# A change to a kernel

A Trainium2 kernel in raw Bass. Each change is traced through the code before it is run; then its result is given, and at the end why.

## The inputs

From the reference program:

~~~python
kernel_name = 'mk_audio_tower_d2_tok_audfeat1024_r4_10583d'
~~~

The reference program's inputs, by name, type and shape:

~~~text
x: float32 [64, 64, 256]
L0_tok_W1: float32 [1024, 256]
L0_tok_b1: float32 [256]
L0_tok_W2: float32 [256, 256]
L0_tok_b2: float32 [256]
L0_attn_w_q: float32 [256, 256]
L0_attn_w_k: float32 [256, 256]
L0_attn_w_v: float32 [256, 256]
L0_attn_w_o: float32 [256, 256]
L0_ffn_w_gate: float32 [256, 8]
L0_ffn_w_expert: float32 [256, 256]
L0_ffn_b_expert: float32 [256]
L1_attn_phazor_real: float32 [256]
L1_attn_phazor_imag: float32 [256]
L1_attn_phazor_init_real: float32 [256]
L1_attn_phazor_init_imag: float32 [256]
L1_attn_last_conv_real: float32 [256]
L1_attn_last_conv_imag: float32 [256]
L1_ffn_Wg: float32 [256, 8]
L1_ffn_W1: float32 [8, 256, 512]
L1_ffn_W2: float32 [8, 256, 512]
L1_ffn_W3: float32 [8, 512, 256]
~~~

## The kernel

This version passes the check below. Parts that the changes do not touch are left out, as marked.

~~~python
from contextlib import ExitStack
import concourse.bass as bass
from concourse import mybir
F32 = mybir.dt.float32
BF16 = mybir.dt.bfloat16
I32 = mybir.dt.int32
ALU = mybir.AluOpType
ACT = mybir.ActivationFunctionType
AX = mybir.AxisListType.X
def audio_tower_kernel(
    nc, x, W1, b1, W2, b2, w_q, w_k, w_v, w_o, w_gate, w_expert, b_expert,
    ph_re, ph_im, pi_re, pi_im, lc_re, lc_im, Wg, M1, M2, M3, out,
):
    P = 128
    B, V, T_IN = x.shape
    DM = W1.shape[1]
    CH = DM // P
    STRIDE = 8
    L = T_IN // STRIDE
    NTOK = B * L
    TILES = NTOK // P
    TS = 4
    STEPS = TILES // TS
    SB = B // STEPS
    SN = TS * P
    BT = P // L
# ... lines 27 to 46 left out
    assert L == 32 and BT == TS and HD == 16 and STEPS == 4 and SLOTS % 2 == 1 and FULL % 2 == 1
# ... lines 48 to 52 left out
    with ExitStack() as ctx:
# ... lines 54 to 90 left out
        H = sb("H", [P, TILES, DM])
# ... lines 92 to 111 left out
        VX_W = BT * TS * NH * VW
# ... lines 113 to 118 left out
        Vx = part(M1s, 0, BT * TS * NH * VW).rearrange("p (b t h n) -> p b t h n", b=BT, t=TS, h=NH)
# ... lines 120 to 190 left out
        psum = ctx.enter_context(nc.psum_tensor("psum", [P, 8, 512], F32))
        bank = [psum[:, i, :] for i in range(8)]
# ... lines 193 to 208 left out
        v_chain, v_ask, v_batch_in, v_xq_rows, v_batch_att, v_oq_rows = (
            sem(n) for n in "v_chain v_ask v_batch_in v_xq_rows v_batch_att v_oq_rows".split())
# ... lines 211 to 221 left out
        p_abs_sum, p_ternaryT, p_layer1, p_layer2, p_batch_in, p_xqT = (
            sem(n) for n in "p_abs_sum p_ternaryT p_layer1 p_layer2 p_batch_in p_xqT".split())
# ... lines 224 to 231 left out
        a_norm3, a_norm4, a_ternaryT, a_pad, a_hidden, a_xqT = (
            sem(n) for n in "a_norm3 a_norm4 a_ternaryT a_pad a_hidden a_xqT".split())
# ... lines 234 to 245 left out
        def done(slot, lag):
            return max(0, min(STEPS, slot - lag + 1))
        def together_of(i):
            return i - (D_LAG - B_LAG) + 1
        def step_of(slot, lag):
            i = slot - lag
            return i if 0 <= i < STEPS else None
        LAGS = range(6)
# ... lines 254 to 256 left out
        def _(sp):
# ... lines 258 to 283 left out
            for i in range(STEPS):
                sp.wait_ge(a_qkv, TS * (i + 1))
                if i > 0:
                    sp.wait_ge(p_values, BT * i)
                for b in range(BT):
# ... lines 289 to 298 left out
            sp.wait_ge(p_values, BT * STEPS)
            sp.wait_ge(p_layer2, TS * STEPS)
            sp.dma_start(M1s[:], M1.rearrange("e (c p) h -> p e c h", p=P)).then_inc(d_moe, 16)
            for i in range(STEPS):
# ... lines 303 to 305 left out
                sp.dma_start(acc_tiles[:, TS * i:TS * (i + 1), :], H[:, TS * i:TS * (i + 1), :]).then_inc(d_acc[i], 16)
# ... lines 307 to 312 left out
        def _(pool):
# ... lines 314 to 330 left out
            gp.affine_select(out=bm, in_=bm, compare_op=ALU.is_ge, fill=0.0, base=0,
                             pattern=[[-L, BT], [0, L]], channel_multiplier=1).then_inc(g_const, 1)
            pool.wait_ge(g_const, 17)
            gp.affine_select(out=bm, in_=bm, compare_op=ALU.is_ge, fill=0.0, base=L - 1,
                             pattern=[[L, BT], [0, L]], channel_multiplier=-1).then_inc(g_const, 1)
# ... lines 336 to 366 left out
            for slot in range(SLOTS_OF_STEPS):
                iA, iB, iC, iD, iN, iS = (step_of(slot, lag) for lag in LAGS)
                if iA == 0:
# ... lines 370 to 378 left out
                if iD is not None:
# ... lines 380 to 385 left out
                if iN is not None:
                    wait(pool, a_norm3, TS * iN)
# ... lines 388 to 390 left out
                if iD is not None:
# ... lines 392 to 465 left out
        def _(act):
            a = nc.scalar
            def pad(i):
                act.wait_ge((d_x0, d_x1)[i % 2], 32 * (i // 2 + 1))
                a.activation(xin[64:128, i % 2, :, T_IN - STRIDE:T_IN],
                             xin[64:128, i % 2, :, T_IN - STRIDE - 1:T_IN - STRIDE].to_broadcast([64, SB, STRIDE]),
                             ACT.Copy).then_inc(a_pad, 1)
            def sort_x(i):
                act.wait_ge(a_pad, i + 1)
                if i == 0:
                    for r in range(RH):
                        a.activation(xr[:, 0, r], xin_r[:, 0, r], ACT.Copy).then_inc(a_plane, 1)
                    return
                wait(act, p_layer1, CH * (i - 1))
                a.activation(xr[:, i % 2, 0:RH], xin_r[:, i % 2, 0:RH], ACT.Copy).then_inc(a_sorted, 1)
            for n, v in enumerate((ph_re, ph_im, pi_re, pi_im, lc_re, lc_im)):
                act.dma_start(vec[:, n, :], v.rearrange("(c p) -> p c", p=P),
                              allow_slow_non_contiguous=True).then_inc(d_vec, 16)
            act.dma_start(b1c[:], b1.rearrange("(c p) -> p c", p=P), allow_slow_non_contiguous=True).then_inc(d_b, 16)
            act.dma_start(biases[:, 0, :], b2.partition_broadcast(P)).then_inc(d_b, 16)
            act.dma_start(biases[:, 1, :], b_expert.partition_broadcast(P)).then_inc(d_b, 16)
            pad(0)
            sort_x(0)
            act.wait_ge(v_exp, 1)
            a.activation(sv[:, 4, :], sv[:, 5, :], ACT.Exp, scale=-1.0).then_inc(a_decay, 1)
            act.wait_ge(d_b, 48)
            def exps(i, batches):
                for b in batches:
                    act.wait_ge(v_less_max, BT * i + b + 1)
                    a.activation(Eb[:, b % 2], Eb[:, b % 2], ACT.Exp).then_inc(a_exp, 1)
            def gate_exp(i):
                act.wait_ge(v_gate_in, i + 1)
                a.activation(r0[:, 3], r0[:, 2], ACT.Exp).then_inc(a_gate, 1)
            def norm(S, i, rows, ready, signal):
                act.wait_ge(ready, i + 1)
                for t in range(TS):
                    a.activation(rows[:, t, :], H[:, TS * i + t, :], ACT.Identity, bias=S["am"][:, t:t + 1],
                                 scale=S["rstd"][:, t:t + 1]).then_inc(signal, 1)
            def att_columns(i):
                act.wait_ge(p_oqT, i + 1)
                wait(act, p_proj, TS * i)
                a.activation(oqT[:].rearrange("p c n -> p (c n)"), bank[3].bitcast(BF16), ACT.Copy).then_inc(a_oqT, 1)
            def norm2_columns(i):
                act.wait_ge(p_norm2T, i + 1)
                a.activation(xT.rearrange("p c n -> p (c n)"), banks(0), ACT.Copy).then_inc(a_norm2T, 1)
            def expert_rows(i):
                wait(act, v_ffn_added, i)
                for t in range(TS):
                    act.wait_ge(p_expert, TS * i + t + 1)
                    a.activation(EO[:, t, :], bank[6 + t % 2][:, 0:DE], ACT.Copy).then_inc(a_expert, 1)
            for slot in range(SLOTS_OF_STEPS):
                iA, iB, iC, iD, iN, iS = (step_of(slot, lag) for lag in LAGS)
                together = iB is not None and iD is not None
                def hidden(c):
                    act.wait_ge(p_layer1, CH * iA + c + 1)
                    wait(act, p_layer2, TS * iA)
                    a.activation(h1T[:, c, :], bank[6 + c], ACT.Relu, bias=b1c[:, c:c + 1]).then_inc(a_hidden, 1)
                if iA is not None:
                    if iA + 1 < STEPS:
                        pad(iA + 1)
                    hidden(0)
                    if iA == 0:
                        hidden(1)
                    if iA + 1 < STEPS:
                        sort_x(iA + 1)
                if iN is not None:
                    gate_exp(iN)
                if together:
                    act.wait_ge(v_norm1_in, together_of(iB))
                    wait(act, p_expert, TS * done(slot - 1, D_LAG))
                    wait(act, v_xq_rows, iB)
                    for t in range(TS):
                        r = a.activation(x1[:, t, :], H[:, TS * iB + t, :], ACT.Identity, bias=nm1[:, t:t + 1],
                                         scale=SB1["rstd"][:, t:t + 1])
                    r.then_inc(a_norm1, 1)
                    act.wait_ge(v_att_scale, together_of(iB))
                    for t in range(TS):
                        r = a.activation(O[iD % 2][:, t, :], O[iD % 2][:, t, :], ACT.Copy, bias=MAGIC,
                                         scale=SD["s"][:, t:t + 1])
# ... lines 545 to 563 stand in the diff
                        a.activation(WT[:, c].rearrange("p w d -> p (w d)"), bank[4 + c].bitcast(BF16), ACT.Copy
                                     ).then_inc(a_ternaryT, 1)
                if iD is not None:
                    att_columns(iD)
                if iB is not None:
# ... lines 569 to 574 stand in the diff
                    wait(act, d_vp, 16 * BT * TS * iB)
                    if iB == 0:
                        act.wait_ge(g_const, 19)
                    for t in range(TS):
                        act.wait_ge(p_qkv, TS * iB + t + 1)
                        qk = bank[(3, 5)[t % 2]]
                        a.activation(qtok[:, t, :], qk[:, 0:DM], ACT.Copy, scale=SB1["sw"][:, 0, t:t + 1])
                        a.activation(ktok[:, 0, DM * t:DM * (t + 1)], qk[:, DM:2 * DM], ACT.Copy,
                                     scale=SB1["sw"][:, 1, t:t + 1])
# ... lines 584 to 590 stand in the diff
                    norm(SE, iN, N3, v_norm3_in, a_norm3)
                    act.wait_ge(p_norm3T, iN + 1)
                    wait(act, v_state_re, iN)
                    wait(act, g_input_im, iN)
                    a.activation(xT3, banks(0), ACT.Copy).then_inc(a_norm3T, 1)
                if iD is not None:
                    wait(act, v_xq_rows, done(slot, B_LAG))
                    norm2_columns(iD)
                if iD is not None:
                    if iD == 0:
                        act.wait_ge(d_zero, 16)
                    expert_rows(iD)
                if iB is not None:
                    act.wait_ge(v_qk, iB + 1)
                    kT = ktok[:, 1, :].rearrange("p (t n k) -> p t n k", t=TS, n=DBLK)
                    for h in range(2):
                        r = a.activation(KT[:, :, :, 32 * h:32 * (h + 1)], kT, ACT.Copy, scale=head_mask[:, h:h + 1])
                    r.then_inc(a_k_masked, 1)
            def norm4_columns(i):
                act.wait_ge(p_norm4T, i + 1)
                wait(act, p_logits, i)
                a.activation(x4T[i].rearrange("p c n -> p (c n)"), banks(0), ACT.Copy).then_inc(a_norm4T, 1)
            def table_rows(n):
                act.wait_ge(v_hot, n + 1)
                a.activation(tables[n][:, :, :, 1, :], in_slot[n], ACT.Copy, scale=row_p[:, 0:1]).then_inc(a_part, 1)
            def gap_exp(n, ts):
                act.wait_ge(v_logit_gap, n)
                a.activation(rs[:, 4, ts], rs[:, 3, ts], ACT.Exp).then_inc(a_pair_gate, 1)
            gate_exp(2)
            act.wait_ge(v_probsT, BT * STEPS)
            norm(SR, 0, X4[0], v_norm4_in, a_norm4)
            act.wait_ge(d_vp, 16 * BT * TS * STEPS)
            norm4_columns(0)
            att_columns(STEPS - 1)
            act.wait_ge(p_values, BT * STEPS)
            norm(SR, 1, X4[1], v_norm4_in, a_norm4)
            norm4_columns(1)
            act.wait_ge(p_scores, BT * STEPS)
            norm(SE, 2, N3_of[2], v_norm3_in, a_norm3)
            act.wait_ge(p_norm3T, 3)
            act.wait_ge(v_state_re, 2)
            act.wait_ge(g_input_im, 2)
            a.activation(xT3, banks(4), ACT.Copy).then_inc(a_norm3T, 1)
            norm2_columns(STEPS - 1)
            gap_exp(1, slice(0, EARLY))
            expert_rows(STEPS - 1)
            table_rows(0)
            gate_exp(3)
            a.activation(silu_ready[:], row_p[:], ACT.Silu)
            def last_norm3():
                act.wait_ge(d_xs[0], 16)
                norm(SE, 3, N3_of[3], v_norm3_in, a_norm3)
            def last_norm3_columns():
                act.wait_ge(p_norm3T, STEPS)
                act.wait_ge(v_columns_read, 1)
                for c in range(CH):
                    r = a.activation(xT3[:, SN * c:SN * (c + 1)], bank[(1, 7)[c]], ACT.Copy)
                r.then_inc(a_norm3T, 1)
            def late_norm4(i):
                wait(act, p_logits, i)
                norm(SR, i, X4[i], v_norm4_in, a_norm4)
            def late_norm4_columns(i):
                act.wait_ge(p_norm4T, i + 1)
                act.wait_ge(p_logits, i)
                for c in range(CH):
                    r = a.activation(x4T[i][:, c, :], bank[(1, 7)[c]], ACT.Copy)
                r.then_inc(a_norm4T, 1)
            def slot_rows(j, u):
                act.wait_ge(p_slotT, j + 1)
                a.activation(xrT[:, u].rearrange("p c n -> p (c n)"), bank[0][:, 0:DM], ACT.Copy).then_inc(a_slotT, 1)
            def slot_silu(j, u):
                act.wait_ge(p_up_h, j + 1)
                a.activation(sil[:, u, :], bank[2], ACT.Silu).then_inc(a_silu, 1)
            def slot_act(j, u):
                act.wait_ge(p_actT, j + 1)
                a.activation(actT[:, u].rearrange("p c n -> p (c n)"), bank[4 + u], ACT.Copy).then_inc(a_actT, 1)
            def slot_out(j):
                act.wait_ge(p_down, j + 1)
                if j == 0:
# ... lines 670 to 709 left out
        def _(dve):
# ... lines 711 to 723 left out
            def sort_x(i):
                dve.wait_ge(a_pad, i + 1)
                if i == 0:
                    for r in range(RH, STRIDE):
                        v.tensor_copy(xr[:, 0, r], xin_r[:, 0, r]).then_inc(v_plane, 1)
                    return
                wait(dve, p_layer1, CH * (i - 1))
                v.tensor_copy(xr[:, i % 2, RH:STRIDE], xin_r[:, i % 2, RH:STRIDE]).then_inc(v_sorted, 1)
            sort_x(0)
# ... lines 733 to 793 left out
            def ssm_tables():
                answered()
                ln(v.memset(CT[:, :, 0:1], 1.0))
                ln(v.memset(ST[:, :, 0:1], 0.0))
                ln(v.tensor_tensor(CT[:, :, 1:2], one(t[12]), one(t[3]), ALU.mult))
                ln(v.tensor_tensor(ST[:, :, 1:2], one(t[13]), one(t[3]), ALU.mult))
                own()
                n = 1
                while n < L:
                    cn = CT[:, :, n:n + 1].to_broadcast([P, CH, n])
                    sn = ST[:, :, n:n + 1].to_broadcast([P, CH, n])
                    q = [tmpT[:, k, :, 0:n] for k in range(4)]
                    ln(v.tensor_tensor(q[0], CT[:, :, 1:n + 1], cn, ALU.mult))
                    ln(v.tensor_tensor(q[1], ST[:, :, 1:n + 1], sn, ALU.mult))
                    ln(v.tensor_tensor(q[2], CT[:, :, 1:n + 1], sn, ALU.mult))
                    ln(v.tensor_tensor(q[3], ST[:, :, 1:n + 1], cn, ALU.mult))
                    own()
                    ln(v.tensor_tensor(CT[:, :, n + 1:2 * n + 1], q[0], q[1], ALU.subtract))
                    ln(v.tensor_tensor(ST[:, :, n + 1:2 * n + 1], q[2], q[3], ALU.add))
                    own()
                    n *= 2
                q = [tmpT[:, k] for k in range(4)]
                bc = lambda k: one(vec[:, k, :]).to_broadcast([P, CH, L])
                ln(v.tensor_tensor(q[0], CT[:, :, 0:L], bc(2), ALU.mult))
                ln(v.tensor_tensor(q[1], ST[:, :, 0:L], bc(3), ALU.mult))
                ln(v.tensor_tensor(q[2], CT[:, :, 0:L], bc(3), ALU.mult))
                ln(v.tensor_tensor(q[3], ST[:, :, 0:L], bc(2), ALU.mult))
                own()
                ln(v.tensor_tensor(Wr[:], q[0], q[1], ALU.add))
                ln(v.tensor_tensor(Wi[:], q[3], q[2], ALU.subtract))
                own()
                c1, s1 = CT[:, :, 1:2], ST[:, :, 1:2]
                ln(v.tensor_tensor(one(t[14]), one(vec[:, 4, :]), c1, ALU.mult))
                ln(v.tensor_tensor(one(t[15]), one(vec[:, 5, :]), s1, ALU.mult))
                ln(v.tensor_tensor(one(t[16]), one(vec[:, 4, :]), s1, ALU.mult))
                ln(v.tensor_tensor(one(t[17]), one(vec[:, 5, :]), c1, ALU.mult))
                own()
                ln(v.tensor_tensor(t[14], t[14], t[15], ALU.subtract))
                ln(v.tensor_tensor(t[16], t[16], t[17], ALU.add))
                own()
                dve.wait_ge(a_decay, 1)
                ln(v.tensor_tensor(t[18], t[14], t[4], ALU.mult))
                ln(v.scalar_tensor_tensor(t[19], t[16], -1.0, t[4], ALU.mult, ALU.mult))
# ... lines 837 to 862 left out
            def minus_max(i, b):
                m = mx[:, b % 2, :]
                s_ = bank[b % 2].rearrange("p (h k) -> p h k", k=32)
                dve.wait_ge(p_scores, BT * i + b + 1)
                ln(v.tensor_reduce(m, s_, AX, ALU.max))
                own()
                wait(dve, v_probsT, BT * i + b - 1)
                v.tensor_tensor(Eb[:, b % 2], s_, m.rearrange("p (h a) -> p h a", a=1).to_broadcast([P, NH, 32]),
                                ALU.subtract).then_inc(v_less_max, 1)
            def turn(i, b):
                dve.wait_ge(a_exp, BT * i + b + 1)
                wait(dve, p_values, BT * i + b - 1)
# ... lines 875 to 897 left out
            def expert_added(i, z):
# ... lines 899 to 911 left out
                for t_ in range(TS):
                    n = TS * i + t_
                    r = v.scalar_tensor_tensor(H[:, n, :], EO[:, t_, 0:DM], rg[:, 5, t_:t_ + 1], H[:, n, :],
# ... lines 915 to 917 left out
                norm_stats(SE, lambda t_: H[:, TS * i + t_, :])
# ... lines 919 to 951 left out
            def ssm_added(i, S, rows):
                dve.wait_ge(p_ssm_rows, i + 1)
                hh = H[:, TS * i:TS * (i + 1), :].rearrange("p t d -> p (t d)")
# ... lines 955 to 960 left out
                norm_stats(S, lambda t_: H[:, TS * i + t_, :])
# ... lines 962 to 988 left out
            def att_added(i):
                for t_ in range(TS):
                    dve.wait_ge(p_proj, TS * i + 2 * (t_ // 2) + 2)
                    hrow = H[:, TS * i + t_, :]
                    ln(v.scalar_tensor_tensor(hrow, bank[6 + t_ // 2][:, DM * (t_ % 2):DM * (t_ % 2 + 1)],
                                              SD["sw"][:, 0, t_:t_ + 1], hrow, ALU.mult, ALU.add))
                own()
                v.engine_nop().then_inc(v_att_added, 1)
                norm_stats(SD, lambda t_: H[:, TS * i + t_, :])
                ask_rstd(SD)
            def att_norm2(i):
                answered()
                for t_ in range(TS):
                    r = v.tensor_scalar(O[i % 2][:, t_, :], H[:, TS * i + t_, :], SD["mv"][:, t_, 0:1],
                                        SD["rstd"][:, t_:t_ + 1], ALU.subtract, ALU.mult)
                r.then_inc(v_norm2, 1)
            for slot in range(SLOTS_OF_STEPS):
                iA, iB, iC, iD, iN, iS = (step_of(slot, lag) for lag in LAGS)
                if iD is not None:
                    Oi = O[iD % 2]
                    att_stats(iD)
                if iB is not None:
                    i = iB
                    dve.wait_ge(a_embed, i + 1)
                    norm_stats(SB1, lambda t_: H[:, TS * i + t_, :])
                    ask_rstd(SB1)
                    def batch_var(later=0):
                        answered(later)
                        ln(v.tensor_tensor(SB1["bs"][:, 1, :], SB1["mv"][:, :, 1], SB1["rstd"][:], ALU.mult))
                        own()
                        v.tensor_tensor(SB1["bs"][:, 0, :], SB1["bs"][:, 1, :], SB1["rstd"][:], ALU.mult
                                        ).then_inc(v_batch_in, 1)
                if iN is not None:
                    if iN == 0:
                        dve.wait_ge(g_const, 24)
                    top_expert(iN)
                together = iB is not None and iD is not None
                if iD is not None:
                    att_center(iD)
                    if iB is not None:
                        batch_var(later=1)
                        v.scalar_tensor_tensor(nm1[:], SB1["mv"][:, :, 0], -1.0, SB1["rstd"][:], ALU.mult, ALU.mult
                                               ).then_inc(v_norm1_in, 1)
                    own()
                    scales(SD, Oi[:], [(3, 1.0)])
                    if together:
                        v.engine_nop().then_inc(v_att_scale, 1)
                    else:
                        att_quant(iD)
                elif iB is not None:
                    batch_var()
                if iC is not None:
                    minus_max(iC, 0)
                    minus_max(iC, 1)
                if iB is not None:
                    if not together:
                        mean, r_ = SB1["mv"][:, :, 0], SB1["rstd"]
                        for t_ in range(TS):
                            ln(v.tensor_scalar(x1[:, t_, :], H[:, TS * iB + t_, :], mean[:, t_:t_ + 1],
                                               r_[:, t_:t_ + 1], ALU.subtract, ALU.mult))
                    dve.wait_ge(p_batch_in, iB + 1)
                    ask(v.tensor_scalar(SB1["bve"][:], bank[2][:, 0:TS], EPS, None, ALU.add))
                    wait(dve, a_qkv, TS * iB)
                    if together:
                        dve.wait_ge(a_norm1, together_of(iB))
                    own()
                    scales(SB1, x1[:], [(0, HD ** -0.5), (1, 1.0), (2, 1.0)])
                    if not together:
                        for t_ in range(TS):
                            ln(v.tensor_scalar(x1[:, t_, :], x1[:, t_, :], SB1["s"][:, t_:t_ + 1], MAGIC,
                                               ALU.mult, ALU.add))
                        own()
                    v.engine_nop().then_inc(v_scales, 1)
                if together:
                    dve.wait_ge(a_att_quant, together_of(iB))
                    wait(dve, p_oqT, iD)
                    v.tensor_scalar(oq[:], Oi[:], MAGIC, 127.0, ALU.subtract, ALU.min).then_inc(v_oq_rows, 1)
                    dve.wait_ge(a_in_quant, together_of(iB))
# ... lines 1067 to 1076 stand in the diff
                    if iS == 0:
                        dve.wait_ge(a_k_masked, STEPS)
                        dve.wait_ge(g_decay, 1 + CH)
                    state_re(iS)
                if iC is not None:
                    turn(iC, 0)
# ... lines 1083 to 1088 stand in the diff
                if iD is not None:
                    att_added(iD)
                if iS is not None:
                    state_im(iS)
                if iC is not None:
                    turn(iC, 2)
                    turn(iC, 3)
                if iD is not None:
                    att_norm2(iD)
                if iB is not None:
                    dve.wait_ge(a_qkv, TS * (iB + 1))
                    wait(dve, p_scores, BT * iB)
                    wait(dve, a_k_masked, iB)
                    if iB == 0:
                        dve.wait_ge(p_ternaryT, CH)
                    v.transpose(QT[:].rearrange("p t n k -> p (t n k)"), qtok[:].rearrange("p t d -> p (t d)"))
                    v.transpose(ktok[:, 1, :], ktok[:, 0, :]).then_inc(v_qk, 1)
                if iC == STEPS - 1:
                    state_turn(0)
                    state_re(1)
                if iC is not None:
                    dve.wait_ge(p_values, BT * (iC + 1))
                    wait(dve, p_norm2T, iC - 1)
                    HB = NH // 4
                    rows = [bank[2 + k][:, 0:HB * TS * VW].rearrange("p (h t n) -> p h t n", h=HB, t=TS)
                            for k in range(4)]
                    recs = [rec[:, :, HB * k:HB * (k + 1)].rearrange("p t (h a) -> p h t a", a=1) for k in range(4)]
                    for k in range(4):
                        ln(v.reciprocal(recs[k], rows[k][:, :, :, HD:VW]))
                    own()
                    for k in range(4):
                        ln(v.tensor_tensor(O[iC % 2][:, :, HB * HD * k:HB * HD * (k + 1)].rearrange("p t (h d) -> p h t d", d=HD),
                                           rows[k][:, :, :, 0:HD], recs[k].to_broadcast([P, HB, TS, HD]), ALU.mult))
                    own()
                    v.engine_nop().then_inc(v_att_rows, 1)
            eb = lambda a_, n_: a_.rearrange("p (a e) -> p a e", a=1).to_broadcast([P, n_, E])
            kt = lambda a_, n_: a_.rearrange("p k (t a) -> p k t a", a=1).to_broadcast([P, 2, a_.shape[2], n_])
            place, slot_in, row_of = (slot_of[:, n] for n in range(3))
            count, F, F_end, F_off, F_at, F_lim = (tb[:, n, :] for n in range(6))
            blocks, used, rest, R_end, R_off, R_at, R_lim, left, W_lim, last_at, F_new, F_skip = (
                tb[:, n, :] for n in range(6, 18))
            def top_two(lo, n, z):
                ts = slice(lo, lo + n)
                here = lg[:, ts, :]
                ln(v.tensor_copy(here, z[:, 0:n * E].rearrange("p (t e) -> p t e", e=E)))
                own()
                best(here, rs[:, 0, ts], rs[:, 1, ts], ra[:, 0, ts], ra[:, 2, ts], ra[:, 3, ts])
                ln(v.scalar_tensor_tensor(ra[:, 4, ts], ra[:, 0, ts], -1e30, here, ALU.mult, ALU.add))
                own()
                best(ra[:, 4, ts], rs[:, 2, ts], rs[:, 1, ts], ra[:, 1, ts], ra[:, 2, ts], ra[:, 3, ts])
                v.tensor_tensor(mask2[:, ts, :], ra[:, 0, ts], ra[:, 1, ts], ALU.add).then_inc(v_mask2, 1)
                v.tensor_tensor(rs[:, 3, ts], rs[:, 2, ts], rs[:, 0, ts], ALU.subtract).then_inc(v_logit_gap, 1)
            def ranks(lo, n, z):
                ln(v.tensor_copy(ra[:, 7, lo:lo + n, :], z[:, 0:n * E].rearrange("p (t e) -> p t e", e=E)))
                own()
            def whole(out, counts, half):
                ln(v.tensor_scalar(out, counts, half, 1.0 / P, ALU.add, ALU.mult))
                own()
                ln(v.tensor_scalar(out, out, MAGIC, None, ALU.add))
                own()
                ln(v.tensor_scalar(out, out, MAGIC, None, ALU.subtract))
                own()
            def full_blocks(counts):
                whole(F, counts, -(P - 1) / 2)
                ln(v.tensor_tensor_scan(F_end, ones_e[:], F, 0.0, ALU.mult, ALU.add))
                ln(v.tensor_scalar(F_lim, F, float(P), None, ALU.mult))
                own()
                ln(v.tensor_tensor(F_off, F_end, F, ALU.subtract))
                own()
                ln(v.tensor_scalar(F_at, F_off, float(P), -1.0, ALU.mult, ALU.add))
                own()
            def used_blocks():
                ln(v.tensor_scalar(left, F_off, -1.0, float(FULL_EARLY), ALU.mult, ALU.add))
                own()
                ln(v.tensor_tensor(used, left, F, ALU.min))
                own()
                ln(v.tensor_scalar(used, used, 0.0, None, ALU.max))
                own()
                ln(v.tensor_scalar(R_lim, used, float(P), None, ALU.mult))
# ... lines 1168 to 1439 left out
        def _(pe):
            mm = nc.tensor.matmul
            tr = nc.tensor.transpose
            def layer1(i, slot, c):
# ... lines 1444 to 1448 left out
                wait(pe, a_expert, TS * done(slot - 1, D_LAG))
# ... lines 1450 to 1462 left out
            def layer2(i):
                pe.wait_ge(a_hidden, CH * (i + 1))
                if i == 0:
                    pe.wait_ge(d_w2, 16)
                    pe.wait_ge(v_biases, 1)
                for t in range(TS):
                    z = bank[6 + t // 2][:, DM * (t % 2):DM * (t % 2 + 1)]
                    for c in range(CH):
                        mm(z, h1T[:, c, P * t:P * (t + 1)], W2s[:, c, :], start=(c == 0), stop=False)
                    mm(z, ones_b[:], bias3[:, 0, :], start=False, stop=True).then_inc(p_layer2, 1)
            def scores(i, slot, batches):
                pe.wait_ge(a_k_masked, i + 1)
                wait(pe, a_norm2T, done(slot - 1, D_LAG))
                wait(pe, a_norm3T, done(slot - 1, N_LAG))
                for b in batches:
                    wait(pe, v_less_max, BT * i + b - 1)
                    for n in range(DBLK):
                        for t in range(TS):
                            last = mm(bank[b % 2][32 * t:32 * t + 32, 64 * n:64 * n + 64],
                                      QT[32 * b:32 * b + 32, t, n, :], KT[32 * b:32 * b + 32, t, n, :],
                                      start=True, stop=True)
                    last.then_inc(p_scores, 1)
            def values(i, slot, batches):
                pe.wait_ge(d_vp, 16 * BT * TS * (i + 1))
                wait(pe, a_qkv, TS * done(slot, B_LAG))
                pe.wait_ge(v_probsT, BT * i + batches[-1] + 1)
# ... lines 1489 to 1506 left out
                last.then_inc(p_norm3T, 1)
            def norm4_columns(i, z):
                for t in range(TS):
                    pe.wait_ge(a_norm4, TS * i + t + 1)
                    for c in range(CH):
                        last = tr(z[c][:, P * t:P * (t + 1)], X4[i][:, t, P * c:P * (c + 1)], ident[:])
                last.then_inc(p_norm4T, 1)
            def logits(i, z):
                pe.wait_ge(a_norm4T, i + 1)
                for t in range(TS):
                    for c in range(CH):
                        last = mm(z[:, E * t:E * (t + 1)], x4T[i][:, c, P * t:P * (t + 1)],
                                  Wgs[:, c, :], start=(c == 0), stop=(c == CH - 1))
                last.then_inc(p_logits, 1)
            def places0(i, to):
                pe.wait_ge(v_gate_in, i + 1)
                mk = mask_b[:]
                z = to[:, 0:TS * E].rearrange("p (t e) -> p t e", e=E)
                here = TS * i
                mm(z, tri_b[:], mk[:, here:here + TS, :], start=True, stop=False)
                for n in range(here):
                    mm(z, ones_b[:], mk[:, n:n + 1, :].to_broadcast([P, TS, E]), start=False, stop=False)
                for t in range(TS - 1):
                    last = mm(z[:, t + 1:TS, :], ones_b[:], mk[:, here + t:here + t + 1, :].to_broadcast([P, TS - 1 - t, E]),
                              start=False, stop=(t == TS - 2))
                last.then_inc(p_places, 1)
            def att_mean(i):
                pe.wait_ge(v_batch_att, i + 1)
                mm(bank[3][:, 0:2 * TS], batch_mean[:], SD["bs"][:].rearrange("p a t -> p (a t)"),
                   start=True, stop=True).then_inc(p_batch_att, 1)
            def att_columns(i):
                pe.wait_ge(v_oq_rows, i + 1)
                for c in range(CH):
                    for t in range(TS):
                        last = tr(bank[3].bitcast(BF16)[:, SN * c + P * t:SN * c + P * (t + 1)],
                                  oq[:, t, P * c:P * (c + 1)], ident_b[:])
                last.then_inc(p_oqT, 1)
            def att_proj(i):
                pe.wait_ge(a_oqT, i + 1)
                for t in range(TS):
                    for c in range(CH):
                        last = mm(bank[6 + t // 2][:, DM * (t % 2):DM * (t % 2 + 1)], oqT[:, c, P * t:P * (t + 1)],
                                  WT[:, c, 3, :], start=(c == 0), stop=(c == CH - 1))
                    last.then_inc(p_proj, 1)
            def norm2_columns(i):
                pe.wait_ge(v_norm2, i + 1)
                for c in range(CH):
                    for t in range(TS):
                        last = tr(bank[c][:, P * t:P * (t + 1)], O[i % 2][:, t, P * c:P * (c + 1)], ident[:])
                last.then_inc(p_norm2T, 1)
            def expert_rows(i):
                pe.wait_ge(a_norm2T, i + 1)
                pe.wait_ge(v_att_added, i + 1)
                for t in range(TS):
                    wait(pe, a_expert, TS * i + t - 1)
                    z = bank[6 + t % 2]
                    mm(z[:, 0:DE], xT[:, 0, P * t:P * (t + 1)], WE[:, 0, :], start=True, stop=False)
                    mm(z[:, 0:DM], ones_b[:], bias3[:, 1, :], start=False, stop=False)
                    mm(z[:, 0:DE], xT[:, 1, P * t:P * (t + 1)], WE[:, 1, :], start=False, stop=True
                       ).then_inc(p_expert, 1)
            for slot in range(SLOTS_OF_STEPS):
                iA, iB, iC, iD, iN, iS = (step_of(slot, lag) for lag in LAGS)
                if iA is not None:
                    layer1(iA, slot, 0)
                if iA == 0:
                    pe.wait_ge(g_const, 19)
                    pe.wait_ge(v_abs_sum, 1)
                    mm(bank[2][:, 0:4], ones[:], wsum[:], start=True, stop=True).then_inc(p_abs_sum, 1)
                if iD is not None:
                    pe.wait_ge(v_att_rows, done(slot - 1, C_LAG))
                    att_mean(iD)
                if iN is not None:
                    places0(iN, bank[6])
                if iB is not None:
                    pe.wait_ge(v_batch_in, iB + 1)
                    wait(pe, v_att_rows, done(slot - 1, C_LAG))
                    mm(bank[2][:, 0:TS], batch_mean[:], SB1["bs"][:, 0, :], start=True, stop=True).then_inc(p_batch_in, 1)
                if iC is not None:
# ... lines 1585 to 1590 stand in the diff
                    for c in range(CH):
                        for w in range(4):
                            for o in range(CH):
# ... lines 1594 to 1618 stand in the diff
                    for t in range(TS):
                        wait(pe, a_qkv, TS * iB + t - 1)
                        for c in range(CH):
                            mm(bank[(3, 5)[t % 2]], xqT[:, c, P * t:P * (t + 1)],
                               WT[:, c, 0:2, :].rearrange("p w d -> p (w d)"), start=(c == 0), stop=(c == CH - 1))
                        for c in range(CH):
# ... lines 1625 to 1630 stand in the diff
                    wait(pe, v_less_max, BT * done(slot, C_LAG))
                    wait(pe, a_norm2T, done(slot - 1, D_LAG))
                    norm3_columns(iN, bank[0:2])
                if iC is not None:
                    values(iC, slot, range(2, BT))
                if iD is not None:
                    wait(pe, v_less_max, BT * done(slot, C_LAG))
                    wait(pe, a_norm3T, done(slot, N_LAG))
                    norm2_columns(iD)
                if iD is not None:
                    if iD == 0:
                        pe.wait_ge(d_we, 48)
                    expert_rows(iD)
            def places2(n, lo, hi, counted, z):
                pe.wait_ge(v_mask2, n + 1)
                w = hi - lo + counted
                zt = z[:, 0:w * E].rearrange("p (t e) -> p t e", e=E)
                mm(zt, tri_b[:], mask2[:, lo:lo + w, :], start=True, stop=False)
                for t in range(lo + w - 1):
                    here = max(t + 1, lo)
                    last = mm(zt[:, here - lo:w, :], ones_b[:], mask2[:, t:t + 1, :].to_broadcast([P, lo + w - here, E]),
                              start=False, stop=(t == lo + w - 2))
                last.then_inc(p_places2, 1)
            def slot_tables(n, tiles, width, z):
                pe.wait_ge(a_part, n + 1)
                pe.wait_ge(v_tile, n + 1)
                for t in range(tiles):
                    pe.wait_ge(v_row, t // TS + 1)
                    for k in range(2):
                        last = mm(z[:, 0:2 * width], in_row[t // TS][:, k, t % TS, :],
                                  tables[n][:, k, t].rearrange("p w a -> p (w a)"),
                                  start=(t == 0 and k == 0), stop=(t == tiles - 1 and k == 1))
                last.then_inc(p_table, 1)
            def gate_columns(n, tiles, width, z):
                pe.wait_ge(v_gate_table, n + 1)
                for t in range(tiles):
                    for k in range(2):
                        last = mm(z[:, 0:3 * width], in_row[t // TS][:, k, t % TS, :],
                                  gate_table[n][:, k, t].rearrange("p w a -> p (w a)"),
                                  start=(t == 0 and k == 0), stop=(t == tiles - 1 and k == 1))
                last.then_inc(p_gate_table, 1)
            last = STEPS - 1
            pe.wait_ge(v_att_rows, STEPS)
            state_rows(0, bank[4:6])
            att_mean(last)
            pe.wait_ge(a_expert, TS * last)
            places0(2, bank[6])
            pe.wait_ge(v_ssm_added, 1)
            state_rows(1, bank[4:6])
            pe.wait_ge(a_norm3T, 2)
            pe.wait_ge(a_norm2T, last)
            norm4_columns(0, bank[0:2])
            logits(0, bank[2])
            att_columns(last)
            norm4_columns(1, bank[0:2])
            pe.wait_ge(v_kept, 3)
            att_proj(last)
            logits(1, bank[2][:, E * TS:])
            pe.wait_ge(v_ssm_added, 2)
            norm3_columns(2, bank[4:6])
            norm2_columns(last)
            places2(0, 0, EARLY, 1, bank[2])
            expert_rows(last)
            slot_tables(0, EARLY, FULL_EARLY, bank[3])
            pe.wait_ge(a_norm2T, STEPS)
            pe.wait_ge(a_norm3T, 3)
            pe.wait_ge(v_slot_expert, 1)
            pe.wait_ge(d_moe, 32)
            pe.wait_ge(d_m3, 16)
            slot_in = (d_fetch0, d_fetch1)
            def slot_rows(j, u, loads):
                pe.wait_ge(slot_in[u], loads)
                if isinstance(j, int) and j == 0:
                    pe.wait_ge(a_norm4T, 2)
                else:
                    pe.wait_ge(a_slotT, j)
                for c in range(CH):
                    last = tr(bank[0][:, P * c:P * (c + 1)], xrow[:, u, P * c:P * (c + 1)], ident[:])
                last.then_inc(p_slotT, 1)
# ... lines 1710 to 1822 left out
~~~

## The check

Each version is built for the chip and then run in the instruction-level simulator with its race detector on. The run must end, and the outputs must be finite and agree with the reference within bounds. A version can fail by a data race, a semaphore race, a deadlock, NaN or inf, wrong values, a read of memory that it has not written, or a refusal by the build. The simulator fills memory that was never written with NaN and refuses most reads of bytes that still belong to an earlier tile.

## Change 1, to the kernel above

~~~diff
--- before.py
+++ after.py
@@ -545,19 +545,22 @@
                     r.then_inc(a_att_quant, 1)
                 if iC is not None:
                     exps(iC, range(0, 2))
-                if iA is not None and iA > 0:
-                    hidden(1)
                 if together:
                     act.wait_ge(v_scales, iB + 1)
                     for t in range(TS):
                         r = a.activation(x1[:, t, :], x1[:, t, :], ACT.Copy, bias=MAGIC, scale=SB1["s"][:, t:t + 1])
                     r.then_inc(a_in_quant, 1)
-                if iA is not None:
+                if iA is not None and iA > 0:
+                    hidden(1)
+                def embed(i):
                     for k in range(2):
-                        act.wait_ge(p_layer2, TS * iA + 2 * (k + 1))
-                        r = a.activation(H[:, TS * iA + 2 * k:TS * iA + 2 * k + 2, :].rearrange("p t d -> p (t d)"),
+                        act.wait_ge(p_layer2, TS * i + 2 * (k + 1))
+                        r = a.activation(H[:, TS * i + 2 * k:TS * i + 2 * k + 2, :].rearrange("p t d -> p (t d)"),
                                          bank[6 + k], ACT.Copy)
                     r.then_inc(a_embed, 1)
+                layer2_last = iB is not None and iD is None
+                if iA is not None and not layer2_last:
+                    embed(iA)
                 if iA == 0:
                     for c in range(CH):
                         act.wait_ge(p_ternaryT, c + 1)
@@ -569,6 +572,8 @@
                     act.wait_ge(p_xqT, iB + 1)
                     wait(act, p_qkv, TS * iB)
                     a.activation(xqT[:].rearrange("p c n -> p (c n)"), bank[4].bitcast(BF16), ACT.Copy).then_inc(a_xqT, 1)
+                if iC is not None and iN is None:
+                    exps(iC, range(2, BT))
                 if iB is not None:
                     act.wait_ge(v_scales, iB + 1)
                     wait(act, v_qk, iB)
@@ -584,7 +589,9 @@
                         a.activation(vtok[:, t, :, 0:HD],
                                      bank[(2, 4)[t % 2]][:, 0:DM].rearrange("p (h d) -> p h d", d=HD),
                                      ACT.Copy, scale=SB1["sw"][:, 2, t:t + 1]).then_inc(a_qkv, 1)
-                if iC is not None:
+                if iA is not None and layer2_last:
+                    embed(iA)
+                if iC is not None and iN is not None:
                     exps(iC, range(2, BT))
                 if iN is not None:
                     wait(act, p_norm3T, iN)
@@ -1067,10 +1074,6 @@
                 if iB is not None:
                     wait(dve, p_xqT, iB)
                     v.tensor_scalar(xq[:], x1[:], MAGIC, 127.0, ALU.subtract, ALU.min).then_inc(v_xq_rows, 1)
-                if iA is not None and iA + 1 < STEPS:
-                    sort_x(iA + 1)
-                if iB == 0:
-                    ssm_tables()
                 if iN is not None:
                     expert_added(iN, bank[6])
                 if iS is not None:
@@ -1083,6 +1086,10 @@
                     turn(iC, 1)
                     minus_max(iC, 2)
                     minus_max(iC, 3)
+                if iA is not None and iA + 1 < STEPS:
+                    sort_x(iA + 1)
+                if iB == 0:
+                    ssm_tables()
                 if iN is not None:
                     answered()
                     minus_mean(SE, v_norm3_in)
@@ -1585,6 +1592,10 @@
                     scores(iC, slot, range(0, 2))
                 if iA is not None:
                     layer1(iA, slot, 1)
+                layer2_last = iB is not None and iD is None
+                if iC is not None:
+                    scores(iC, slot, range(2, BT))
+                if iA == 0:
                     layer2(iA)
                 if iA == 0:
                     pe.wait_ge(v_ternary, 1)
@@ -1594,25 +1605,25 @@
                                 last = tr(bank[4 + c].bitcast(BF16)[:, DM * w + P * o:DM * w + P * (o + 1)],
                                           wter[:, w, o, P * c:P * (c + 1)], ident_b[:])
                         last.then_inc(p_ternaryT, 1)
-                if iC is not None:
-                    scores(iC, slot, range(2, BT))
                 if iD is not None:
                     att_columns(iD)
                 if iB is not None:
+                    if iB == 0:
+                        pe.wait_ge(a_ternaryT, CH)
                     pe.wait_ge(v_xq_rows, iB + 1)
                     for c in range(CH):
                         for t in range(TS):
                             last = tr(bank[4].bitcast(BF16)[:, SN * c + P * t:SN * c + P * (t + 1)],
                                       xq[:, t, P * c:P * (c + 1)], ident_b[:])
                     last.then_inc(p_xqT, 1)
+                if iA is not None and iA > 0 and not layer2_last:
+                    layer2(iA)
                 if iD is not None:
                     wait(pe, a_embed, done(slot, A_LAG))
                     wait(pe, a_expert, TS * done(slot - 1, D_LAG))
                     wait(pe, v_kept, done(slot, N_LAG))
                     att_proj(iD)
                 if iB is not None:
-                    if iB == 0:
-                        pe.wait_ge(a_ternaryT, CH)
                     pe.wait_ge(a_xqT, iB + 1)
                     wait(pe, a_oqT, done(slot, D_LAG))
                     pe.wait_ge(v_xq_rows, iB + 1)
@@ -1625,6 +1636,8 @@
                             last = mm(bank[(2, 4)[t % 2]][:, 0:DM], xqT[:, c, P * t:P * (t + 1)],
                                       WT[:, c, 2, :], start=(c == 0), stop=(c == CH - 1))
                         last.then_inc(p_qkv, 1)
+                if iA is not None and layer2_last:
+                    layer2(iA)
                 if iC is not None:
                     values(iC, slot, range(0, 2))
                 if iN is not None:
~~~

### Trace

1. Hunks in order.
 - ACT: `hidden(1)` for iA > 0 moves behind the `a_in_quant` block (bank 7, h1T, `a_hidden`).
 - ACT: the embed copy becomes `embed(i)` (banks 6 and 7 to H, `a_embed`). It stays in place unless `layer2_last`, otherwise it follows the qkv copies.
 - ACT: `exps(iC, range(2, BT))` runs before the qkv copies when iN is None (Eb, `v_less_max`, `a_exp`).
 - DVE: `sort_x(iA + 1)` and `ssm_tables()` move behind `minus_max(iC, 3)`.
 - PE: scores of batches 2 and 3 move ahead of layer2 (banks 0 and 1).
 - PE: layer2 stays early only for iA == 0. It goes behind the xqT transposes in general, and behind qkv when `layer2_last`.
 - PE: `pe.wait_ge(a_ternaryT, CH)` moves ahead of the transposes into bank 4.

2. Slots. LAGS is 0 to 5 and STEPS is 4. The tail handles D of step 3, N of 2 and 3, and S from 1, so the loop appears to have six slots: 0: A0; 1: A1 B0; 2: A2 B1 C0; 3: A3 B2 C1 D0; 4: B3 C2 D1 N0; 5: C3 D2 N1 S0. `together` holds in slots 3 and 4. `layer2_last` holds with an iA in slots 1 and 2. Both engines compute the flag from the same expression, so layer2 is issued and embedded exactly once per step: 0 early, 1 and 2 late, 3 in the middle.

3. Slot 0. PE: layer1(0,0), abs sum, layer1(0,1), layer2(0), ternary transposes. ACT: both `hidden`, `sort_x(1)`, `embed(0)` waiting for `p_layer2` 2 and 4, then the ternary copies. This is the old order, so no wait moves.

4. Slot 1, a cycle? PE waits `a_ternaryT` 2 (ACT, slot 0), then `v_xq_rows` 1, transposes into bank 4, runs qkv, then layer2(1). ACT: `hidden(0)`, `sort_x(2)`, `hidden(1)` (needs `p_layer1` 4, issued earlier on PE), the xqT copy, qkv copies, then `embed(1)` waiting for `p_layer2` 6 and 8. PE qkv needs `a_xqT` and `a_qkv`, both ahead of `embed(1)` on ACT. layer2(1) needs `a_hidden` 4, also ahead. No cycle.

5. Does the new bank 4 order lose protection? The ternary copies read banks 4 and 5. The wait on `a_ternaryT` now stands ahead of the xqT transposes as well as ahead of the products that read WT. In slot 2, bank 4 still held V of t = 3 from slot 1. `v_xq_rows` 2 follows DVE's `wait(dve, a_qkv, TS * iB)` = 4, so that reader has ended.

6. Can layer1(2, 0) in slot 2 overwrite bank 6 while the late `embed(1)` reads it? Before the change, qkv's wait on `a_xqT` also covered `embed(1)`; now it does not. The waits of `layer1` at lines 1444 to 1448 are partly left out. In the passing code, however, layer1(1, 0) follows slot 0's ternary transposes, and no printed line before it implies `a_embed` 1: DVE's `sort_x(1)` does not read the embed result, and ACT's `sort_x(1)` precedes `embed(0)`. That pair is a bank 6 write against an ACT read, so layer1 must carry its own guard in the left-out lines. A guard on the previous embed covers slot 2 too. The exact line is not printed.

7. Some other users of banks 6 and 7: `hidden(c)` reads its bank before layer2 writes, by `pe.wait_ge(a_hidden, CH * (i + 1))`. h1T is rewritten only after `wait(act, p_layer2, TS * iA)`; in slot 2 that is 8, reached at the end of PE's slot 1. att_proj(0) in slot 3 waits `a_embed` `done(3, 0)` = 4, and layer2(3) precedes it. The Trainium skill's PSUM page names PE writes against engine reads in one bank and quadrant as a collision; these waits hold them apart.

8. H readers: B1's statistics wait `a_embed` 2, B2 waits 3. `embed(1)` and `embed(2)` are merely later, before ACT's next slot. `r.then_inc(a_embed, 1)` stays on the second copy, as in the old block.

9. Slot 2, scores and exps. PE: scores(0, 0–1), layer1(2,1), scores for b = 2 (wait `v_less_max` 1) and b = 3 (wait 2). DVE's `minus_max(0,0)` and `(0,1)` stand before its wait on `p_batch_in`, and need only `p_scores` 1 and 2. PE then reaches xqT. ACT: exps 0–1, `hidden(1)`, xqT copy, then exps 2–3 needing `v_less_max` 3 and 4. DVE reaches those after xq, `turn(0)` and `turn(1)`, which need `a_exp` 1 and 2 and no earlier values. The `v_probsT` waits 1 and 2 come from those turns. None needs ACT's qkv copies of this slot, so ACT continues.

10. The rest of slot 2. `turn(0, 2)` waits `p_values` 1. PE reaches values(0, 0–1) after qkv and layer2(2). qkv is drained by ACT after the exps; layer2(2) needs `a_hidden` 6, already issued. values waits `a_qkv` 8, ahead of `embed(2)` on ACT. DVE's transposes then wait `a_qkv` 8 and `p_scores` 4. All progress.

11. The moved `sort_x(3)` on DVE: it waits `a_pad` 4 (ACT's first work in slot 2) and `p_layer1` 4 (slot 1). Its reader, layer1(3), is in slot 3. `sort_x(2)` and `ssm_tables` run in slot 1, where iC, iN and iS are None, so their place there is effectively unchanged.

12. Slot 3, the tightest. ACT: norm1, att_quant, exps 0–1, in_quant, `hidden(1)`, `embed(3)`, att_columns(0), xqT, exps 2–3, qkv. PE: scores 2–3 (`v_less_max` 5 and 6, early DVE work), att_columns (`v_oq_rows` 1), xqT (`v_xq_rows` 3), layer2(3), att_proj. Does `embed(3)` wait for something behind it on ACT? `v_oq_rows` needs `a_att_quant`, and `v_xq_rows` needs `a_in_quant`; both precede it. Had `hidden(1)` and embed stood ahead of in_quant, a loop would exist; here they do not. att_proj needs `a_embed` 4 and then `a_oqT`, in that ACT order.

13. Exps 2–3 in slot 3 need `minus_max(1, 2..3)`, which follow `turn(1,0)` and `turn(1,1)`. Those wait `p_values` 3 and 4, from slot 2's values. `att_added(0)`, which needs `p_proj`, comes after them on DVE. No loop. Eb's halves are rewritten only after `v_probsT`, so no overlap.

14. Slots 4 and 5: iA is None and iN is set, so the exps keep their old place, and scores 2–3 already stood just ahead of att_columns. Unchanged.

15. Weighing: no new operand, space or counter source appears; every moved wait is met by earlier work. The riskiest access is layer1's write of bank 6 against the late `embed(1)`, closed by layer1's own guard, inferred from slot 0 to slot 1. The slot 3 chain is closed by `a_in_quant` preceding `embed(3)`. The forecast is that the version passes.

Verdict before the run: it passes the check (chance of passing: 85 in 100).

### Result

The version passed the check. It also gave the right result on a Trainium2 chip.

## Why change 1 passed

A near version failed with a data race:

~~~text
PsumBankConflict: PSUM bank conflict (core 0): PE WRITE(psum) and the earlier Activation READ(psum) both use PSUM bank 4, partitions 0-31, and nothing orders them: the earlier instruction is Activation instruction #21 and engine PE is only synchronized with Activation instructions through #20.
Prior Instruction I-679 : ACT Activation wait:S[p_ternaryT]>=1 out=[dt.bfloat16@WT_set:[[2048, 128], [1, 1024]]] in=[dt.bfloat16@psum_set+4096:[[8192, 128], [1, 1024]], 0, 1, 0] func=ActivationFunctionType.Copy  update:S[a_ternaryT]++1
[cut]
~~~

From that version to this one:

~~~diff
--- before.py
+++ after.py
@@ -1609,4 +1609,6 @@
                     att_columns(iD)
                 if iB is not None:
+                    if iB == 0:
+                        pe.wait_ge(a_ternaryT, CH)
                     pe.wait_ge(v_xq_rows, iB + 1)
                     for c in range(CH):
@@ -1623,6 +1625,4 @@
                     att_proj(iD)
                 if iB is not None:
-                    if iB == 0:
-                        pe.wait_ge(a_ternaryT, CH)
                     pe.wait_ge(a_xqT, iB + 1)
                     wait(pe, a_oqT, done(slot, D_LAG))
~~~

The easiest place to break is bank 4 in slot 1, where iB is 0. In slot 0 ACT copies `bank[4 + c]` into WT; in slot 1 PE transposes `xq` into `bank[4]`.

In the kernel before the change, `layer2(1)` stood ahead of those transposes. Its `pe.wait_ge(a_hidden, CH * (i + 1))`, with the value 4, comes after both ternary copies in ACT's order. The change sends `layer2(1)` behind qkv, so that cover is lost. `pe.wait_ge(v_xq_rows, iB + 1)` does not replace it: the printed chain from DVE reaches back only to `a_embed`, which ACT signals before the ternary copies.

This version moves `pe.wait_ge(a_ternaryT, CH)` ahead of the transposes. The near version lacks just that. Its message names a PE write against Activation instruction #21, which waits `p_ternaryT` for 1 and writes `WT`; its source offset of 4096 bf16 elements is 8192 bytes, the start of bank 4. PE was ordered only through #20, likely the second copy of `embed(0)`.

The deciding rule, that two engines using one bank and quadrant must be ordered, comes from the message and the Trainium skill's PSUM page. The near version on a chip: not run.

The trace in hindsight. Step 5 decided it: it asks whether bank 4 loses protection and closes on the `a_ternaryT` wait standing ahead of the transposes. It does not say which protection went, namely the `a_hidden` wait in `layer2(1)`. Step 15 ranks bank 6 as riskiest, while the near run shows bank 4 was the tight place. Step 6 rested on left-out lines of `layer1`; the pass shows that some order holds between the late `embed(1)` and the later bank 6 writes in the simulator, but not which line gives it. The same pass settles the deadlock questions of steps 4, 9, 10, 12 and 13.

To carry over. When a block of matmuls is moved later on PE, list what its waits also ordered, here the ACT copies before `a_hidden`, and check that each PSUM bank written in the gap is still ordered after its earlier reads.
